# A change to a kernel

A Trainium2 kernel in raw Bass. Each change is traced through the code before it is run; then its result is given, and at the end why.

## The inputs

From the reference program:

~~~python
kernel_name = 'mk_audio_tower_d2_tok_audfeat1024_r4_10583d'
~~~

The reference program's inputs, by name, type and shape:

~~~text
x: float32 [64, 64, 256]
L0_tok_W1: float32 [1024, 256]
L0_tok_b1: float32 [256]
L0_tok_W2: float32 [256, 256]
L0_tok_b2: float32 [256]
L0_attn_w_q: float32 [256, 256]
L0_attn_w_k: float32 [256, 256]
L0_attn_w_v: float32 [256, 256]
L0_attn_w_o: float32 [256, 256]
L0_ffn_w_gate: float32 [256, 8]
L0_ffn_w_expert: float32 [256, 256]
L0_ffn_b_expert: float32 [256]
L1_attn_phazor_real: float32 [256]
L1_attn_phazor_imag: float32 [256]
L1_attn_phazor_init_real: float32 [256]
L1_attn_phazor_init_imag: float32 [256]
L1_attn_last_conv_real: float32 [256]
L1_attn_last_conv_imag: float32 [256]
L1_ffn_Wg: float32 [256, 8]
L1_ffn_W1: float32 [8, 256, 512]
L1_ffn_W2: float32 [8, 256, 512]
L1_ffn_W3: float32 [8, 512, 256]
~~~

## The kernel

This version passes the check below. Parts that the changes do not touch are left out, as marked.

~~~python
from contextlib import ExitStack
import concourse.bass as bass
from concourse import mybir
F32 = mybir.dt.float32
BF16 = mybir.dt.bfloat16
I32 = mybir.dt.int32
ALU = mybir.AluOpType
ACT = mybir.ActivationFunctionType
AX = mybir.AxisListType.X
def audio_tower_kernel(
    nc, x, W1, b1, W2, b2, w_q, w_k, w_v, w_o, w_gate, w_expert, b_expert,
    ph_re, ph_im, pi_re, pi_im, lc_re, lc_im, Wg, M1, M2, M3, out,
):
    P = 128
    B, V, T_IN = x.shape
    DM = W1.shape[1]
    CH = DM // P
    STRIDE = 8
    L = T_IN // STRIDE
# ... lines 20 to 22 left out
    STEPS = TILES // TS
    SB = B // STEPS
    SN = TS * P
    BT = P // L
    NH = 16
    HD = DM // NH
    DBLK = DM // 32
    VW = HD + 1
# ... lines 31 to 33 left out
    HID = M1.shape[2]
# ... lines 35 to 47 left out
    HALVED = [FULL + n for n, kind in enumerate(ORDER) if kind == "T"]
# ... lines 49 to 54 left out
    assert L == 32 and BT == TS and HD == 16 and STEPS == 4 and SLOTS % 2 == 0 and FULL % 2 == 1
# ... lines 56 to 59 left out
    with ExitStack() as ctx:
        def sb(name, shape, dt=F32):
            return ctx.enter_context(nc.sbuf_tensor(name, shape, dt))
        def sem(name):
            return ctx.enter_context(nc.semaphore(name))
        def part(t, lo, n):
            a = t[:]
            if len(a.shape) > 2:
                a = a.rearrange(" ".join(["p"] + [f"d{i}" for i in range(len(a.shape) - 1)]) + " -> p ("
                                + " ".join(f"d{i}" for i in range(len(a.shape) - 1)) + ")")
            return a[:, lo:lo + n]
# ... lines 71 to 92 left out
        M1s = sb("M1s", [P, E, CH, HID])
        M2s = sb("M2s", [P, E, CH, HID])
# ... lines 95 to 102 left out
        xqT = sb("xqT", [P, CH, SN], BF16)
        oq = sb("oq", [P, TS, DM], BF16)
        oqT = sb("oqT", [P, CH, SN], BF16)
# ... lines 106 to 109 left out
        vtok = sb("vtok", [P, TS, NH, VW])
        QT = sb("QT", [P, TS, DBLK, 32])
        KT = sb("KT", [P, TS, DBLK, 64])
        Eb = sb("Eb", [P, 2, NH, 32])
        PT = sb("PT", [P, 2, NH, 32])
        O = [sb(f"O{u}", [P, TS, DM]) for u in range(2)]
        N3 = sb("N3", [P, TS, DM])
        xT3 = sb("xT3", [P, CH * SN])[:]
        RT = sb("RT", [P, CH * SN])[:]
        X4 = [part(m, 0, TS * DM).rearrange("p (t d) -> p t d", t=TS) for m in (Eb, PT, x1, vtok)]
        VX_W = BT * TS * NH * VW
        W1s = part(M1s, VX_W, STRIDE * DM).rearrange("p (r d) -> p r d", r=STRIDE)
        h1T = part(M1s, VX_W + STRIDE * DM, CH * SN).rearrange("p (c n) -> p c n", c=CH)
        xin = part(M3s, 0, 2 * SB * T_IN).rearrange("p (u b t) -> p u b t", u=2, b=SB)
# ... lines 124 to 129 stand in the diff
        wter = PT[:].rearrange("p a h k -> p (a h k)").bitcast(BF16).rearrange("p (w c n) -> p w c n", w=4, c=CH)
        uR = [part(ktok, u * CH * SN, CH * SN) for u in range(2)]
        uI = part(qtok, 0, CH * SN)
        ra = part(N3, 0, 8 * TILES * E).rearrange("p (s t e) -> p s t e", s=8, t=TILES)
        biases = part(N3, 0, 2 * DM).rearrange("p (a d) -> p a d", a=2)
        bias_rest = part(N3, 2 * DM, 2 * DM).rearrange("p (a d) -> p a d", a=2)
        bias_part = part(O[0], 0, 2 * DM).bitcast(BF16).rearrange("p (a b d) -> p a b d", a=2, b=2)
        in_row = [part(m, 0, 2 * TS * P).rearrange("p (k t m) -> p k t m", k=2, t=TS) for m in (xqT, xq, oq, oqT)]
        def slot_tiles(m, lo, n, t):
            return part(m, lo, n * t).bitcast(BF16).rearrange("p (k t a) -> p k t a", k=2, t=t)
        def table_tiles_of(m, lo, n, t):
            return part(m, lo, 2 * n * t).bitcast(BF16).rearrange("p (k t w a) -> p k t w a", k=2, t=t, w=2)
        def gate_tiles(m, lo, n, t):
            return part(m, lo, 3 * n * t).bitcast(BF16).rearrange("p (k t m a) -> p k t m a", k=2, t=t, m=3)
        def cmp_rows(lo, n):
            return part(W2s, lo, n * E).rearrange("p (a e) -> p a e", e=E)
# ... lines 146 to 150 left out
        gate_table = [gate_tiles(W2s, 3 * n0, FULL_EARLY, EARLY), gate_tiles(PT, 0, MORE, FIRST),
# ... lines 152 to 154 left out
        xrow = part(KT, 0, 2 * DM).rearrange("p (u d) -> p u d", u=2)
        xrT = part(KT, 2 * DM, 2 * DM).rearrange("p (u c n) -> p u c n", u=2, c=CH)
        actT = part(KT, 4 * DM, 2 * HID).rearrange("p (u c n) -> p u c n", u=2, c=HC)
        x4T = [m.rearrange("p (c n) -> p c n", c=CH) for m in
               [part(vtok, 0, CH * SN)] * (STEPS - 1) + [part(WT, 0, 2 * CH * SN).bitcast(F32)]]
        N3_of = [N3[:]] * (STEPS - 2) + [part(m, 0, TS * DM).rearrange("p (t d) -> p t d", t=TS) for m in (QT, Eb)]
        sil = part(QT, 0, 2 * HID).rearrange("p (u n) -> p u n", u=2)
        yrow = part(O[0], 0, 4 * DM).rearrange("p (u d) -> p u d", u=4)
        spare_hot = part(Eb, 0, E * HP).bitcast(BF16).rearrange("p (e r) -> p e r", e=E)
        spare_high = part(Eb, E * HP, 2 * E).rearrange("p (k e) -> p k e", k=2)
        spare_used = part(Eb, E * HP + 2 * E, 2 * E).rearrange("p (e h) -> p e h", h=2)
        spare_rank = part(Eb, E * HP + 4 * E, 2 * E)
        spare_free = part(Eb, E * HP + 6 * E, E).bitcast(BF16)
# ... lines 168 to 173 left out
        mx = sb("mx", [P, 2, NH])
        nm1 = sb("nm1", [P, TS])
        rec = sb("rec", [P, TS, NH])
        vec = sb("vec", [P, 6, CH])
        sv = sb("sv", [P, 20, CH])
# ... lines 179 to 183 left out
        r0 = part(tmpT, 0, 8 * TS * E).rearrange("p (s t e) -> p s t e", s=8, t=TS)
# ... lines 185 to 198 left out
        gate_part = sb("gate_part", [P, 3, 2, TILES], BF16)
        gate_slot = sb("gate_slot", [P, SLOTS])
        half_row = sb("half_row", [P, 3, 2, TILES])
        exf = sb("exf", [P, SLOTS])
        exi = sb("exi", [P, SLOTS], I32)
        psum = ctx.enter_context(nc.psum_tensor("psum", [P, 8, 512], F32))
# ... lines 205 to 212 stand in the diff
        d_fetch0, d_fetch1, d_deliver = (sem(n) for n in "d_fetch0 d_fetch1 d_deliver".split())
        v_spare_free, p_spare_rank, v_spare_hot, p_spare = (
            sem(n) for n in "v_spare_free p_spare_rank v_spare_hot p_spare".split())
        d_rows = [sem(f"d_rows{i}") for i in range(STEPS)]
        v_gate_table, v_gate_slot, p_gate_table = (
            sem(n) for n in "v_gate_table v_gate_slot p_gate_table".split())
        g_const, g_pow, g_input_im, g_turned, v_state_re, v_state_im = (
            sem(n) for n in "g_const g_pow g_input_im g_turned v_state_re v_state_im".split())
        g_decay = sem("g_decay")
        v_tile, v_dst, v_ssm_added = (sem(n) for n in "v_tile v_dst v_ssm_added".split())
        v_chain, v_ask, v_batch_in, v_xq_rows, v_batch_att, v_oq_rows = (
            sem(n) for n in "v_chain v_ask v_batch_in v_xq_rows v_batch_att v_oq_rows".split())
        v_att_added, v_norm2, v_scales, v_qk, v_less_max, v_probsT = (
            sem(n) for n in "v_att_added v_norm2 v_scales v_qk v_less_max v_probsT".split())
        v_att_rows, v_abs_sum, v_ternary, v_ssm_out, v_mask = (
            sem(n) for n in "v_att_rows v_abs_sum v_ternary v_ssm_out v_mask".split())
        v_mask2, v_slot_expert, v_exp, v_gated, v_gate_in = (
            sem(n) for n in "v_mask2 v_slot_expert v_exp v_gated v_gate_in".split())
        v_logit_gap, v_norm3_in, v_norm4_in, v_columns_read, v_hot, v_row, v_src = (
            sem(n) for n in "v_logit_gap v_norm3_in v_norm4_in v_columns_read v_hot v_row v_src".split())
        v_kept, v_ffn_added, v_ranked, v_scan_in = (sem(n) for n in "v_kept v_ffn_added v_ranked v_scan_in".split())
        v_norm1_in, v_att_scale, a_norm1, a_att_quant, a_in_quant, a_norm2 = (
            sem(n) for n in "v_norm1_in v_att_scale a_norm1 a_att_quant a_in_quant a_norm2".split())
        p_abs_sum, p_ternaryT, p_layer1, p_layer2, p_batch_in, p_xqT = (
            sem(n) for n in "p_abs_sum p_ternaryT p_layer1 p_layer2 p_batch_in p_xqT".split())
        p_qkv, p_scores, p_values, p_batch_att, p_oqT, p_proj = (
            sem(n) for n in "p_qkv p_scores p_values p_batch_att p_oqT p_proj".split())
        p_norm2T, p_expert, p_places, p_places2, p_norm3T, p_ssm_rows = (
            sem(n) for n in "p_norm2T p_expert p_places p_places2 p_norm3T p_ssm_rows".split())
        p_norm4T, p_logits, p_slotT, p_up_h, p_up_g, p_actT = (
            sem(n) for n in "p_norm4T p_logits p_slotT p_up_h p_up_g p_actT".split())
        p_down, p_table = (
            sem(n) for n in "p_down p_table".split())
        a_norm3, a_norm4, a_ternaryT, a_pad, a_hidden, a_xqT = (
            sem(n) for n in "a_norm3 a_norm4 a_ternaryT a_pad a_hidden a_xqT".split())
        a_qkv, a_exp, a_oqT, a_norm2T, a_norm3T, a_norm4T = (
            sem(n) for n in "a_qkv a_exp a_oqT a_norm2T a_norm3T a_norm4T".split())
        a_pair_gate, a_gate, a_decay, a_slotT, a_silu, a_actT = (
            sem(n) for n in "a_pair_gate a_gate a_decay a_slotT a_silu a_actT".split())
        a_slot_out, a_embed, a_expert, a_k_masked, a_part = (
            sem(n) for n in "a_slot_out a_embed a_expert a_k_masked a_part".split())
        a_sorted, v_biases, a_plane, v_plane, v_weight_scale, a_weights = (
            sem(n) for n in "a_sorted v_biases a_plane v_plane v_weight_scale a_weights".split())
        block = ctx.enter_context(nc.Block())
        def wait(eng, s, n):
            if n > 0:
                eng.wait_ge(s, n)
# ... lines 260 to 269 left out
        LAGS = range(6)
# ... lines 271 to 273 left out
        def _(sp):
            w1_v = W1.rearrange("(v s r) d -> s v r d", s=2, r=STRIDE)
            xv = x.rearrange("b v t -> v b t")
            def load_x(i):
                s_x = (d_x0, d_x1)[i % 2]
                sp.dma_start(xin[0:64, i % 2], xv[:, SB * i:SB * (i + 1), :]).then_inc(s_x, 16)
                sp.dma_start(xin[64:128, i % 2, :, 0:T_IN - STRIDE],
# ... lines 281 to 287 stand in the diff
            sp.dma_start(W2s[:], W2.rearrange("(c p) d -> p c d", p=P)).then_inc(d_w2, 16)
            load_x(1)
            sp.dma_start(WE[:, :, 0:DM], w_expert.rearrange("(c p) d -> p c d", p=P)).then_inc(d_we, 16)
            sp.dma_start(WE[:, :, DM:], w_gate.rearrange("(c p) d -> p c d", p=P)).then_inc(d_we, 16)
            sp.dma_start(Wgs[:], Wg.rearrange("(c p) d -> p c d", p=P)).then_inc(d_we, 16)
            for i in range(2, STEPS):
                sp.wait_ge(a_plane, RH)
                wait(sp, a_sorted, i - 2)
                sp.wait_ge(v_plane, (STRIDE - RH) * (i - 1))
                load_x(i)
            sp.wait_ge(g_const, 19)
            for i in range(STEPS):
                sp.wait_ge(a_qkv, TS * (i + 1))
                if i > 0:
                    sp.wait_ge(p_values, BT * i)
                for b in range(BT):
# ... lines 304 to 316 stand in the diff
            for i in range(STEPS):
                sp.wait_ge(a_norm4, TS * (i + 1))
                sp.dma_start(xs_tiles[:, TS * i:TS * (i + 1), :], X4[i]).then_inc(d_xs[i], 16)
                sp.wait_ge(v_ssm_added, i + 1)
                sp.dma_start(out_tiles[:, TS * i:TS * (i + 1), :], H[:, TS * i:TS * (i + 1), :]).then_inc(d_rows[i], 16)
            sp.wait_ge(d_deliver, delivered(SLOTS - 1))
        @block.gpsimd
        def _(pool):
# ... lines 325 to 341 left out
            gp.affine_select(out=bm, in_=bm, compare_op=ALU.is_ge, fill=0.0, base=0,
                             pattern=[[-L, BT], [0, L]], channel_multiplier=1).then_inc(g_const, 1)
            pool.wait_ge(g_const, 16)
            gp.affine_select(out=bm, in_=bm, compare_op=ALU.is_ge, fill=0.0, base=L - 1,
                             pattern=[[L, BT], [0, L]], channel_multiplier=-1).then_inc(g_const, 1)
            gp.memset(vtok[:], 1.0).then_inc(g_const, 1)
            gp.memset(Vx, 0.0).then_inc(g_const, 1)
# ... lines 349 to 352 left out
            gp.iota(unread[:], pattern=[[0, 1]], base=P, channel_multiplier=1,
                    allow_small_or_imprecise_dtypes=True).then_inc(g_const, 1)
            gp.iota(expert_no[:], pattern=[[1, E]], base=0, channel_multiplier=0,
                    allow_small_or_imprecise_dtypes=True).then_inc(g_const, 1)
            asked = [0]
            def power(dst, src):
# ... lines 359 to 365 stand in the diff
                return a.rearrange("p c (a l) -> p c a l", a=1).to_broadcast([P, CH, SB, L])
            def input_im(i):
                pool.wait_ge(v_scan_in, i + 1)
                wait(pool, v_ssm_out, i)
                gp.tensor_tensor(cbl(uI), cbl(xT3), table(Wi[:]), ALU.mult).then_inc(g_input_im, 1)
# ... lines 371 to 377 left out
            for slot in range(SLOTS_OF_STEPS):
                iA, iB, iC, iD, iN, iS = (step_of(slot, lag) for lag in LAGS)
                if iA == 0:
                    pool.wait_ge(a_decay, 1)
                    gp.memset(RT, 0.0).then_inc(g_decay, 1)
                    pool.wait_ge(g_decay, 1)
                    rt = RT.rearrange("p (c b l) -> p c b l", c=CH, l=L)
# ... lines 385 to 390 stand in the diff
                    power(SD["rsb"][:], SD["bve"][:])
                if iB is not None:
                    power(SB1["rsb"][:], SB1["bve"][:])
                if iN is not None:
                    wait(pool, a_norm3, TS * iN)
                    power(SE["rstd"][:], SE["ve"][:])
# ... lines 397 to 401 left out
                if iD is not None:
                    power(SD["rstd"][:], SD["ve"][:])
# ... lines 404 to 406 left out
            def rstd_norm3(i):
                pool.wait_ge(a_norm3, TS * i)
                power(SE["rstd"][:], SE["ve"][:])
            def rstd_norm4(i):
                wait(pool, a_norm4, TS * i)
                power(SR["rstd"][:], SR["ve"][:])
# ... lines 413 to 416 left out
            power(SD["rsb"][:], SD["bve"][:])
            rstd_norm4(1)
            rstd_norm3(2)
            power(SD["rstd"][:], SD["ve"][:])
# ... lines 421 to 436 left out
            def deliver(j):
# ... lines 438 to 444 left out
                elif j < FULL:
# ... lines 446 to 467 left out
            for j in range(SLOTS):
                split = j - 1 in HALVED
                if split:
# ... lines 471 to 481 left out
                if split:
                    deliver_high(j - 1)
                elif j > 0:
# ... lines 485 to 487 left out
        def _(act):
            a = nc.scalar
            def pad(i):
                act.wait_ge((d_x0, d_x1)[i % 2], 32 * ((i + 1) // 2) + (16 if i % 2 == 0 else 0))
                a.activation(xin[64:128, i % 2, :, T_IN - STRIDE:T_IN],
                             xin[64:128, i % 2, :, T_IN - STRIDE - 1:T_IN - STRIDE].to_broadcast([64, SB, STRIDE]),
                             ACT.Copy).then_inc(a_pad, 1)
            def sort_first():
                act.wait_ge(d_x0, 16)
                a.activation(xr[64:128, 0, :, :, L - 1],
                             xin[0:64, 0, :, T_IN - 1:T_IN].rearrange("p b (r t) -> p r b t", r=1)
                             .to_broadcast([64, STRIDE, SB, 1]).rearrange("p r b t -> p r (b t)"),
                             ACT.Copy).then_inc(a_pad, 1)
                for r in range(RH):
                    a.activation(xr[0:64, 0, r], xin_r[0:64, 0, r], ACT.Copy)
                    a.activation(xr[64:128, 0, r, :, 0:L - 1], xin_r[0:64, 0, r, :, 1:L], ACT.Copy).then_inc(a_plane, 1)
            def sort_x(i):
                act.wait_ge(a_pad, i + 1)
                wait(act, p_layer1, CH * (i - 1))
                a.activation(xr[:, i % 2, 0:RH], xin_r[:, i % 2, 0:RH], ACT.Copy).then_inc(a_sorted, 1)
# ... lines 508 to 510 left out
            act.dma_start(b1c[:], b1.rearrange("(c p) -> p c", p=P), allow_slow_non_contiguous=True).then_inc(d_b, 16)
            act.dma_start(biases[:, 0, :], b2.partition_broadcast(P)).then_inc(d_b, 16)
            act.dma_start(biases[:, 1, :], b_expert.partition_broadcast(P)).then_inc(d_b, 16)
            sort_first()
            act.wait_ge(d_b, 48)
            def exps(i, batches):
                for b in batches:
                    act.wait_ge(v_less_max, BT * i + b + 1)
                    a.activation(Eb[:, b % 2], Eb[:, b % 2], ACT.Exp).then_inc(a_exp, 1)
            def gate_exp(i):
                act.wait_ge(v_gate_in, i + 1)
                a.activation(r0[:, 3], r0[:, 2], ACT.Exp).then_inc(a_gate, 1)
            def norm(S, i, rows, ready, signal):
                act.wait_ge(ready, i + 1)
                for t in range(TS):
                    a.activation(rows[:, t, :], H[:, TS * i + t, :], ACT.Identity, bias=S["am"][:, t:t + 1],
                                 scale=S["rstd"][:, t:t + 1]).then_inc(signal, 1)
# ... lines 528 to 531 left out
            def att_quant(i):
                act.wait_ge(v_att_scale, i + 1)
                for t in range(TS):
                    r = a.activation(O[i % 2][:, t, :], O[i % 2][:, t, :], ACT.Copy, bias=MAGIC,
                                     scale=SD["s"][:, t:t + 1])
                r.then_inc(a_att_quant, 1)
            def norm2_rows(i):
                act.wait_ge(v_norm2, i + 1)
                for t in range(TS):
                    a.activation(O[i % 2][:, t, :], H[:, TS * i + t, :], ACT.Identity, bias=SD["am"][:, t:t + 1],
                                 scale=SD["rstd"][:, t:t + 1]).then_inc(a_norm2, 1)
# ... lines 543 to 550 left out
            def keys_masked(i):
                act.wait_ge(v_qk, i + 1)
                kT = ktok[:, 1, :].rearrange("p (t n k) -> p t n k", t=TS, n=DBLK)
                for h in range(2):
                    r = a.activation(KT[:, :, :, 32 * h:32 * (h + 1)], kT, ACT.Copy, scale=head_mask[:, h:h + 1])
                r.then_inc(a_k_masked, 1)
            for slot in range(SLOTS_OF_STEPS):
                iA, iB, iC, iD, iN, iS = (step_of(slot, lag) for lag in LAGS)
# ... lines 559 to 565 left out
                def hidden(c):
                    act.wait_ge(p_layer1, CH * iA + c + 1)
                    wait(act, p_layer2, TS * iA)
                    a.activation(h1T[:, c, :], bank[6 + c], ACT.Relu, bias=b1c[:, c:c + 1]).then_inc(a_hidden, 1)
                if iA == 0:
                    hidden(0)
                    act.wait_ge(v_weight_scale, 1)
# ... lines 573 to 584 stand in the diff
                    if iC is not None and not together:
                        exps(iC, range(0, 2))
                    hidden(0)
                    if iA + 1 < STEPS:
                        sort_x(iA + 1)
                if iN is not None and not (iN <= 1):
                    gate_exp(iN)
                if together:
# ... lines 593 to 595 left out
                    for t in range(TS):
                        r = a.activation(x1[:, t, :], H[:, TS * iB + t, :], ACT.Identity, bias=nm1[:, t:t + 1],
                                         scale=SB1["rstd"][:, t:t + 1])
                    r.then_inc(a_norm1, 1)
                    att_quant(iD)
                elif iD is not None:
                    att_quant(iD)
                if iN is not None and (iN <= 1):
                    gate_exp(iN)
                if iC is not None and (together or iA is None):
                    exps(iC, range(0, 2))
                if together:
                    act.wait_ge(v_scales, iB + 1)
                    for t in range(TS):
                        r = a.activation(x1[:, t, :], x1[:, t, :], ACT.Copy, bias=MAGIC, scale=SB1["s"][:, t:t + 1])
                    r.then_inc(a_in_quant, 1)
                if iA == 0:
                    for c in range(CH):
                        act.wait_ge(p_ternaryT, c + 1)
                        a.activation(WT[:, c].rearrange("p w d -> p (w d)"), bank[4 + c].bitcast(BF16), ACT.Copy
# ... lines 616 to 629 stand in the diff
                    act.wait_ge(v_scales, iB + 1)
                    wait(act, v_qk, iB)
                    wait(act, d_vp, 16 * BT * TS * iB)
                    if iB == 0:
                        act.wait_ge(g_const, 18)
                    for t in range(TS):
                        act.wait_ge(p_qkv, TS * iB + t + 1)
                        qk = bank[(3, 5)[t % 2]]
                        a.activation(qtok[:, t, :], qk[:, 0:DM], ACT.Copy, scale=SB1["sw"][:, 0, t:t + 1])
                        a.activation(ktok[:, 0, DM * t:DM * (t + 1)], qk[:, DM:2 * DM], ACT.Copy,
                                     scale=SB1["sw"][:, 1, t:t + 1])
                        a.activation(vtok[:, t, :, 0:HD],
                                     bank[(2, 4)[t % 2]][:, 0:DM].rearrange("p (h d) -> p h d", d=HD),
                                     ACT.Copy, scale=SB1["sw"][:, 2, t:t + 1]).then_inc(a_qkv, 1)
                if iA is not None and iA > 0 and iC is None:
                    embed(iA)
                if iC is not None and iN is not None:
                    exps(iC, range(2, BT))
                if iN is not None:
                    wait(act, p_norm3T, iN)
                    norm(SE, iN, N3, v_norm3_in, a_norm3)
                    act.wait_ge(p_norm3T, iN + 1)
                    wait(act, v_state_re, iN)
                    wait(act, g_input_im, iN)
# ... lines 654 to 669 left out
            def table_rows(n):
                act.wait_ge(v_hot, n + 1)
                a.activation(tables[n][:, :, :, 1, :], in_slot[n], ACT.Copy, scale=row_p[:, 0:1]).then_inc(a_part, 1)
            def gap_exp(n, ts):
                act.wait_ge(v_logit_gap, n)
                a.activation(rs[:, 4, ts], rs[:, 3, ts], ACT.Exp).then_inc(a_pair_gate, 1)
            gate_exp(2)
            act.wait_ge(v_probsT, BT * STEPS)
            norm(SR, 0, X4[0], v_norm4_in, a_norm4)
            act.wait_ge(d_vp, 16 * BT * TS * STEPS)
            norm4_columns(0)
            att_quant(STEPS - 1)
            act.wait_ge(p_values, BT * STEPS)
# ... lines 683 to 685 left out
            act.wait_ge(p_scores, BT * STEPS)
# ... lines 687 to 699 left out
            def last_norm3_columns():
                act.wait_ge(p_norm3T, STEPS)
                act.wait_ge(v_columns_read, 1)
                for c in range(CH):
                    r = a.activation(xT3[:, SN * c:SN * (c + 1)], bank[(1, 7)[c]], ACT.Copy)
# ... lines 705 to 723 left out
            def slot_out(j):
# ... lines 725 to 732 left out
                a.activation(yrow[:, j % 4, :], bank[6][:, 0:DM], ACT.Copy, scale=gate_slot[:, COLUMN[j]:COLUMN[j] + 1]
# ... lines 734 to 770 left out
        def _(dve):
# ... lines 772 to 781 left out
                asked[0] += 1
                ins.then_inc(v_ask, 1)
            def answered(later=0):
                dve.wait_ge(g_pow, asked[0] - later)
            def sort_first():
                dve.wait_ge(d_x0, 16)
# ... lines 788 to 797 stand in the diff
            ln(v.tensor_reduce(head_sum[:], ident[:].rearrange("p (b d) -> p b d", d=HD), AX, ALU.add))
            own()
            ln(v.tensor_reduce(head_mask[:], head_sum[:].rearrange("p (n h) -> p h n", h=2), AX, ALU.add))
            dve.wait_ge(d_att, 64)
            v.tensor_reduce(wsum[:], wraw, AX, ALU.add, apply_absolute_value=True).then_inc(v_abs_sum, 1)
            dve.wait_ge(d_vec, 96)
            pr, pim = vec[:, 0, :], vec[:, 1, :]
            t = [sv[:, k, :] for k in range(20)]
# ... lines 806 to 810 left out
            v.tensor_tensor(t[5], t[5], t[6], ALU.add).then_inc(v_exp, 1)
# ... lines 812 to 814 left out
            dve.wait_ge(d_b, 48)
            hi, mid = bias_part[:, 0], bias_part[:, 1]
            ln(v.tensor_copy(hi, biases))
# ... lines 818 to 820 left out
            ln(v.tensor_tensor(bias_rest, biases, hi, ALU.subtract))
# ... lines 822 to 824 left out
            ln(v.tensor_scalar(bias3[:], hi, ident[:, 0:1], None, ALU.mult))
# ... lines 826 to 839 left out
            ln(v.tensor_tensor(t[14], t[12], t[12], ALU.mult))
            ln(v.tensor_tensor(t[15], t[13], t[13], ALU.mult))
            own()
            ask(v.tensor_tensor(t[2], t[14], t[15], ALU.add))
            dve.wait_ge(a_weights, 1)
            allw = wraw.rearrange("p w n -> p (w n)")
# ... lines 846 to 852 stand in the diff
                ln(v.memset(CT[:, :, 0:1], 1.0))
                ln(v.memset(ST[:, :, 0:1], 0.0))
                ln(v.tensor_tensor(CT[:, :, 1:2], one(t[12]), one(t[3]), ALU.mult))
                ln(v.tensor_tensor(ST[:, :, 1:2], one(t[13]), one(t[3]), ALU.mult))
                own()
                n = 1
# ... lines 859 to 890 left out
                dve.wait_ge(a_decay, 1)
                ln(v.tensor_tensor(t[18], t[14], t[4], ALU.mult))
                ln(v.scalar_tensor_tensor(t[19], t[16], -1.0, t[4], ALU.mult, ALU.mult))
            def norm_stats(S, rows, written=None):
                read = []
                for t_ in range(TS):
                    if written is not None and t_ < TS - 1:
                        own(written[t_])
                    elif written is not None:
# ... lines 900 to 923 left out
            def score_rows(b):
                return bank[b % 2].rearrange("p (h k) -> p h k", k=32)
            def row_max(i, b):
                dve.wait_ge(p_scores, BT * i + b + 1)
                return ln(v.tensor_reduce(mx[:, b % 2, :], score_rows(b), AX, ALU.max))
# ... lines 929 to 934 stand in the diff
                less_max(i, b, row_max(i, b))
            def minus_max_pair(i, b):
                found = [row_max(i, b), row_max(i, b + 1)]
                less_max(i, b, found[0])
# ... lines 939 to 946 stand in the diff
            def best(logits, m, tie, oh, s1_, s2_):
                ln(v.tensor_reduce(m, logits, AX, ALU.max))
                own()
                chosen(logits, m, tie, oh, s1_, s2_)
            def chosen(logits, m, tie, oh, s1_, s2_):
# ... lines 952 to 1112 left out
            def qk_turned(i):
                dve.wait_ge(a_qkv, TS * (i + 1))
                wait(dve, p_scores, BT * i)
# ... lines 1116 to 1120 left out
            def att_rows(i):
                dve.wait_ge(p_values, BT * (i + 1))
                wait(dve, p_norm2T, i - 1)
                HB = NH // 4
                rows = [bank[2 + k][:, 0:HB * TS * VW].rearrange("p (h t n) -> p h t n", h=HB, t=TS)
                        for k in range(4)]
                recs = [rec[:, :, HB * k:HB * (k + 1)].rearrange("p t (h a) -> p h t a", a=1) for k in range(4)]
                sums = [ln(v.reciprocal(recs[k], rows[k][:, :, :, HD:VW])) for k in range(4)]
                for k in range(4):
                    own(sums[k])
                    r = v.tensor_tensor(O[i % 2][:, :, HB * HD * k:HB * HD * (k + 1)].rearrange("p t (h d) -> p h t d", d=HD),
                                        rows[k][:, :, :, 0:HD], recs[k].to_broadcast([P, HB, TS, HD]), ALU.mult)
                r.then_inc(v_att_rows, 1)
                dve.wait_ge(v_att_rows, i + 1)
            for slot in range(SLOTS_OF_STEPS):
                iA, iB, iC, iD, iN, iS = (step_of(slot, lag) for lag in LAGS)
                if iD is not None:
                    Oi = O[iD % 2]
# ... lines 1139 to 1144 stand in the diff
                        own()
                        v.tensor_tensor(SB1["bs"][:, 0, :], SB1["bs"][:, 1, :], SB1["rstd"][:], ALU.mult
                                        ).then_inc(v_batch_in, 1)
                if iN is not None and not (iN <= 1):
                    top_expert(iN)
                together = iB is not None and iD is not None
# ... lines 1151 to 1154 left out
                elif iB is not None:
                    batch_var()
                if iN is not None and (iN <= 1):
                    dve.wait_ge(g_const, 23)
                    top_expert(iN)
                if iC is not None:
                    minus_max_pair(iC, 0)
# ... lines 1162 to 1188 left out
                if iN is not None:
                    expert_added(iN, bank[6])
                if iS is not None:
                    if iS == 0:
                        dve.wait_ge(a_k_masked, STEPS)
                        dve.wait_ge(g_decay, 1 + CH)
                    state_re(iS)
                if iC is not None:
# ... lines 1197 to 1221 stand in the diff
                    qk_turned(iB)
                if iC == STEPS - 1:
                    state_turn(0)
                    state_re(1)
                if iC is not None and not values_first:
                    att_rows(iC)
                    att_stats(iC)
# ... lines 1229 to 1619 left out
        def _(pe):
            mm = nc.tensor.matmul
            tr = nc.tensor.transpose
            def keep_busy(n, z):
                for _ in range(n):
                    mm(z, ident_b[:], bias3[:].rearrange("p a d -> p (a d)"), start=True, stop=True)
            def layer1(i, c, lo=0, hi=STRIDE):
                if c == 0 and lo == 0:
                    if i == 0:
                        pe.wait_ge(d_w1, 32)
                        pe.wait_ge(a_pad, 1)
                    wait(pe, a_embed, i)
                order = list(range(RH, STRIDE)) + list(range(RH))
                for n, r in list(enumerate(order))[lo:hi]:
# ... lines 1634 to 1639 stand in the diff
                    last = mm(bank[6 + c], W1s[:, r, P * c:P * (c + 1)],
                              xr[:, i % 2, r].rearrange("p b l -> p (b l)"),
                              start=(n == 0), stop=(n == STRIDE - 1))
                if hi == STRIDE:
                    last.then_inc(p_layer1, 1)
            def layer2(i):
                pe.wait_ge(a_hidden, CH * (i + 1))
                if i == 0:
                    pe.wait_ge(d_w2, 16)
# ... lines 1649 to 1654 left out
            def scores(i, slot, batches):
# ... lines 1656 to 1658 left out
                for b in batches:
                    wait(pe, v_less_max, BT * i + b - 1)
# ... lines 1661 to 1666 left out
            def values(i, slot, batches):
                pe.wait_ge(d_vp, 16 * BT * TS * (i + 1))
                if slot < STEPS:
                    pe.wait_ge(a_xqT, slot)
                    pe.wait_ge(v_xq_rows, slot)
                    wait(pe, a_oqT, done(slot, D_LAG))
                else:
                    wait(pe, a_qkv, TS * done(slot, B_LAG))
                pe.wait_ge(v_probsT, BT * i + batches[-1] + 1)
                for h in range(NH):
# ... lines 1677 to 1683 stand in the diff
                for t in range(TS):
                    for c in range(CH):
                        last = tr(z[t // 2][:, DM * (t % 2) + P * c:DM * (t % 2) + P * (c + 1)],
                                  uR[i % 2][:, SN * c + P * t:SN * c + P * (t + 1)], ident[:])
                last.then_inc(p_ssm_rows, 1)
            def norm3_columns(i, z):
# ... lines 1690 to 1723 left out
            def att_columns(i):
                pe.wait_ge(v_oq_rows, i + 1)
                for c in range(CH):
                    for t in range(TS):
                        last = tr(bank[3].bitcast(BF16)[:, SN * c + P * t:SN * c + P * (t + 1)],
# ... lines 1729 to 1759 left out
            def in_columns(i):
# ... lines 1761 to 1763 left out
                for c in range(CH):
                    for t in range(TS):
                        last = tr(bank[4].bitcast(BF16)[:, SN * c + P * t:SN * c + P * (t + 1)],
# ... lines 1767 to 1787 left out
            layer1(0, 0)
            layer1(0, 1, 0, 2)
            pe.wait_ge(v_abs_sum, 1)
            mm(bank[2][:, 0:4], ones[:], wsum[:], start=True, stop=True).then_inc(p_abs_sum, 1)
            layer1(0, 1, 2)
            layer2(0)
            pe.wait_ge(v_ternary, 1)
            for c in range(CH):
                for w in range(4):
                    for o in range(CH):
# ... lines 1798 to 1809 stand in the diff
            scores(0, 2, range(0, 2))
            layer1(2, 0, 3, 6)
            batch_mean_in(1, 2)
            layer1(2, 0, 6)
            scores(0, 2, range(2, BT))
# ... lines 1815 to 1823 stand in the diff
            pe.wait_ge(a_qkv, TS * 2)
            att_mean(0)
            layer1(3, 0, 5)
            scores(1, 3, range(0, 2))
            layer1(3, 1, 0, 2)
            batch_mean_in(2, 3)
            layer1(3, 1, 2, 5)
            scores(1, 3, range(2, BT))
            layer1(3, 1, 5, 7)
            att_columns(0)
            layer1(3, 1, 7)
# ... lines 1835 to 1845 stand in the diff
            pe.wait_ge(a_qkv, TS * 3)
            att_mean(1)
            pe.wait_ge(d_we, 48)
            pe.wait_ge(a_embed, STEPS)
            expert_rows(0)
            for slot in range(STEPS, SLOTS_OF_STEPS):
                iA, iB, iC, iD, iN, iS = (step_of(slot, lag) for lag in LAGS)
                if iN is not None and not (iN <= 1):
# ... lines 1854 to 1860 stand in the diff
                    places0(iN, bank[6])
                if iC is not None:
                    scores(iC, slot, range(2, BT))
                if iD is not None:
                    att_columns(iD)
                if iB is not None:
# ... lines 1867 to 1873 left out
                if iC is not None:
                    values(iC, slot, range(0, 2))
                if iN is not None:
                    wait(pe, v_less_max, BT * done(slot, C_LAG))
                    wait(pe, a_norm2T, done(slot - 1, D_LAG))
                    norm3_columns(iN, bank[0:2])
                if iC is not None:
                    values(iC, slot, range(2, BT))
                if iD is not None:
                    wait(pe, v_less_max, BT * done(slot, C_LAG))
# ... lines 1884 to 1886 left out
                    if iC == 2:
                        pe.wait_ge(a_expert, TS * iD)
                        keep_busy(6, bank[7])
# ... lines 1890 to 1892 left out
            def places2(n, lo, hi, counted, z):
                pe.wait_ge(v_mask2, n + 1)
                w = hi - lo + counted
# ... lines 1896 to 1935 left out
            keep_busy(10, bank[2])
            pe.wait_ge(v_ssm_added, 1)
            keep_busy(10, bank[2])
# ... lines 1939 to 1944 left out
            keep_busy(4, bank[2])
            logits(0, bank[2])
            keep_busy(12, bank[7])
# ... lines 1948 to 1953 left out
            keep_busy(8, bank[4])
# ... lines 1955 to 1958 left out
            keep_busy(4, bank[6])
            expert_rows(last, range(0, 1))
            keep_busy(4, bank[7])
# ... lines 1962 to 1966 left out
            pe.wait_ge(d_moe, 32)
# ... lines 1968 to 1984 left out
            def slot_up(j, u):
                parts = experts(j)
                pe.wait_ge(a_slotT, j + 1)
                for w, z, signal in ((M1s, bank[2], p_up_h), (M2s, bank[3], p_up_g)):
# ... lines 1989 to 2071 left out
            keep_busy(6, bank[2])
# ... lines 2073 to 2106 left out
~~~

## The check

Each version is built for the chip and then run in the instruction-level simulator with its race detector on. The run must end, and the outputs must be finite and agree with the reference within bounds. A version can fail by a data race, a semaphore race, a deadlock, NaN or inf, wrong values, a read of memory that it has not written, or a refusal by the build. The simulator fills memory that was never written with NaN and refuses most reads of bytes that still belong to an earlier tile.

## Change 1, to the kernel above

~~~diff
--- before.py
+++ after.py
@@ -124,6 +124,9 @@
         xr = part(M2s, 0, 2 * STRIDE * SN).rearrange("p (u r b l) -> p u r b l", u=2, r=STRIDE, b=SB)
         xin_r = xin.rearrange("p u b (l r) -> p u r b l", r=STRIDE)
         RH = 3
+        spare_probs = part(M1s, VX_W + STRIDE * DM + CH * SN, NH * 32).rearrange("p (h k) -> p h k", k=32)
+        def probs_of(i, b):
+            return (PT[:, 0], PT[:, 1], spare_probs, Eb[:, 0])[b] if i < 2 else PT[:, b % 2]
         Vx = part(M1s, 0, BT * TS * NH * VW).rearrange("p (b t h n) -> p b t h n", b=BT, t=TS, h=NH)
         xT = part(x1, 0, CH * SN).rearrange("p (c n) -> p c n", c=CH)
         wraw = part(KT, 0, 4 * CH * DM).rearrange("p (w n) -> p w n", w=4)
@@ -205,8 +208,8 @@
         bank = [psum[:, i, :] for i in range(8)]
         def banks(i):
             return psum[:, i:i + 2, :].rearrange("p a b -> p (a b)")
-        d_w1, d_x0, d_x1, d_w2, d_b, d_att = (
-            sem(n) for n in "d_w1 d_x0 d_x1 d_w2 d_b d_att".split())
+        d_w1, d_w1_rest, d_x0, d_x1, d_w2, d_b, d_att = (
+            sem(n) for n in "d_w1 d_w1_rest d_x0 d_x1 d_w2 d_b d_att".split())
         d_we, d_vec, d_moe, d_m3, d_vp = (
             sem(n) for n in "d_we d_vec d_moe d_m3 d_vp".split())
         d_xs = [sem(f"d_xs{i}") for i in range(STEPS)]
@@ -281,7 +284,9 @@
                              xv[:, SB * i:SB * (i + 1), STRIDE:T_IN]).then_inc(s_x, 16)
             sp.dma_start(xin[0:64, 0], xv[:, 0:SB, :]).then_inc(d_x0, 16)
             for s in range(2):
-                sp.dma_start(W1s[64 * s:64 * s + 64], w1_v[s]).then_inc(d_w1, 16)
+                sp.dma_start(W1s[64 * s:64 * s + 64, RH:STRIDE], w1_v[s][:, RH:STRIDE]).then_inc(d_w1, 16)
+            for s in range(2):
+                sp.dma_start(W1s[64 * s:64 * s + 64, 0:RH], w1_v[s][:, 0:RH]).then_inc(d_w1_rest, 16)
             for n, w in enumerate((w_q, w_k, w_v, w_o)):
                 sp.dma_start(wraw[:, n, :].rearrange("p (c i) -> p c i", c=CH),
                              w.rearrange("(c p) i -> p c i", p=P)).then_inc(d_att, 16)
@@ -304,13 +309,13 @@
                     for t in range(TS):
                         sp.dma_start(Vx[32 * t:32 * t + 32, b, t].rearrange("k h n -> k (h n)"),
                                      vtok[32 * b:32 * b + 32, t].rearrange("k h n -> k (h n)")).then_inc(d_vp, 16)
-                if i == 1:
+                if i == 2:
+                    sp.wait_ge(p_layer1, CH * STEPS)
+                    sp.dma_start(M2s[:], M2.rearrange("e (c p) h -> p e c h", p=P)).then_inc(d_moe, 16)
+                if i == 3:
                     sp.wait_ge(a_sorted, STEPS - 1)
                     sp.wait_ge(v_plane, (STRIDE - RH) * STEPS)
                     sp.dma_start(M3s[:], M3.rearrange("e (c p) d -> p e c d", p=P)).then_inc(d_m3, 16)
-                if i == 2:
-                    sp.wait_ge(p_layer1, CH * STEPS)
-                    sp.dma_start(M2s[:], M2.rearrange("e (c p) h -> p e c h", p=P)).then_inc(d_moe, 16)
             sp.wait_ge(p_values, BT * STEPS)
             sp.wait_ge(p_layer2, TS * STEPS)
             sp.dma_start(M1s[:], M1.rearrange("e (c p) h -> p e c h", p=P)).then_inc(d_moe, 16)
@@ -359,7 +364,6 @@
                 asked[0] += 1
                 pool.wait_ge(v_ask, asked[0])
                 gp.tensor_tensor(dst, src, mhalf[:, 0:src.shape[-1]], ALU.pow).then_inc(g_pow, 1)
-            power(sv[:, 3, :], sv[:, 2, :])
             def cbl(u):
                 return u.rearrange("p (c b l) -> p c b l", c=CH, l=L)
             def table(a):
@@ -385,6 +389,7 @@
                     for c in range(CH):
                         gp.tensor_scalar(rt[:, c, :, 1:L], rt[:, c, :, 1:L], sv[:, 4, c:c + 1], None, ALU.add
                                          ).then_inc(g_decay, 1)
+                    power(sv[:, 3, :], sv[:, 2, :])
                 if iB is not None:
                     power(SB1["rstd"][:], SB1["ve"][:])
                 if iD is not None:
@@ -573,12 +578,12 @@
                     for w in range(4):
                         r = a.activation(wraw[:, w, :], wraw[:, w, :], ACT.Copy, bias=MAGIC, scale=wmi[:, w:w + 1])
                     r.then_inc(a_weights, 1)
+                    act.wait_ge(v_exp, 1)
+                    a.activation(sv[:, 4, :], sv[:, 5, :], ACT.Exp, scale=-1.0).then_inc(a_decay, 1)
                     hidden(1)
                     pad(1)
                     embed(0)
                     sort_x(1)
-                    act.wait_ge(v_exp, 1)
-                    a.activation(sv[:, 4, :], sv[:, 5, :], ACT.Exp, scale=-1.0).then_inc(a_decay, 1)
                 elif iA is not None:
                     if iA + 1 < STEPS:
                         pad(iA + 1)
@@ -616,14 +621,17 @@
                                      ).then_inc(a_ternaryT, 1)
                 if iD is not None:
                     att_columns(iD)
+                if iA == STEPS - 1:
+                    hidden(1)
+                    exps(iC, range(2, BT))
                 if iB is not None:
                     act.wait_ge(p_xqT, iB + 1)
                     wait(act, p_qkv, TS * iB)
                     a.activation(xqT[:].rearrange("p c n -> p (c n)"), bank[4].bitcast(BF16), ACT.Copy).then_inc(a_xqT, 1)
-                if iA is not None and iA > 0:
+                if iC is not None and iA == STEPS - 2:
+                    exps(iC, range(2, BT))
+                if iA is not None and 0 < iA < STEPS - 1:
                     hidden(1)
-                if iC is not None and iN is None:
-                    exps(iC, range(2, BT))
                 if iA is not None and iC is not None:
                     embed(iA)
                 if iB is not None:
@@ -788,10 +796,10 @@
                 for r in range(RH, STRIDE):
                     v.tensor_copy(xr[0:64, 0, r], xin_r[0:64, 0, r])
                     v.tensor_copy(xr[64:128, 0, r, :, 0:L - 1], xin_r[0:64, 0, r, :, 1:L]).then_inc(v_plane, 1)
-            def sort_x(i):
+            def sort_x(i, lo=RH, hi=STRIDE):
                 dve.wait_ge(a_pad, i + 1)
                 wait(dve, p_layer1, CH * (i - 1))
-                for r in range(RH, STRIDE):
+                for r in range(lo, hi):
                     v.tensor_copy(xr[:, i % 2, r], xin_r[:, i % 2, r]).then_inc(v_plane, 1)
             sort_first()
             dve.wait_ge(g_const, 16)
@@ -846,7 +854,7 @@
             ln(v.tensor_scalar(allw, allw, MAGIC, 1.0, ALU.subtract, ALU.min))
             own()
             v.tensor_scalar(wter.rearrange("p w c n -> p (w c n)"), allw, -1.0, None, ALU.max).then_inc(v_ternary, 1)
-            sort_x(1)
+            sort_x(1, RH, STRIDE - 1)
             one = lambda a_: a_.rearrange("p (c a) -> p c a", a=1)
             def ssm_tables():
                 answered()
@@ -929,6 +937,8 @@
             def less_max(i, b, found):
                 own(found)
                 wait(dve, v_probsT, BT * i + b - 1)
+                if b == 0:
+                    wait(dve, p_values, BT * min(i, 2))
                 m = mx[:, b % 2, :].rearrange("p (h a) -> p h a", a=1).to_broadcast([P, NH, 32])
                 v.tensor_tensor(Eb[:, b % 2], score_rows(b), m, ALU.subtract).then_inc(v_less_max, 1)
             def minus_max(i, b):
@@ -939,8 +949,13 @@
                 less_max(i, b + 1, found[1])
             def turn(i, b):
                 dve.wait_ge(a_exp, BT * i + b + 1)
-                wait(dve, p_values, BT * i + b - 1)
-                v.transpose(PT[:, b % 2].rearrange("p h k -> p (h k)"), Eb[:, b % 2].rearrange("p h k -> p (h k)")
+                if i < 2:
+                    wait(dve, p_values, BT * i)
+                    if b == BT - 1:
+                        dve.wait_ge(v_probsT, BT * i + b)
+                else:
+                    dve.wait_ge(p_values, BT * i + max(0, b - 1))
+                v.transpose(probs_of(i, b).rearrange("p h k -> p (h k)"), Eb[:, b % 2].rearrange("p h k -> p (h k)")
                             ).then_inc(v_probsT, 1)
             te = lambda a_: a_.rearrange("p (t a) -> p t a", a=1).to_broadcast([P, a_.shape[-1], E])
             rw = lambda n_: rank_w[:].rearrange("p (a e) -> p a e", a=1).to_broadcast([P, n_, E])
@@ -1139,6 +1154,8 @@
                 if iB is not None:
                     if iB < 2:
                         in_stats(iB)
+                    if iB == 0:
+                        sort_x(1, STRIDE - 1, STRIDE)
                     def batch_var():
                         answered()
                         ln(v.tensor_tensor(SB1["bs"][:, 1, :], SB1["mv"][:, :, 1], SB1["rstd"][:], ALU.mult))
@@ -1197,25 +1214,34 @@
                     turn(iC, 0)
                     turn(iC, 1)
                     minus_max_pair(iC, 2)
-                if iA is not None and 0 < iA < STEPS - 1:
+                if iA is not None and iC is not None and iA + 1 < STEPS:
+                    sort_x(iA + 1, RH, RH + 2)
+                    turn(iC, 2)
+                    turn(iC, 3)
+                    sort_x(iA + 1, RH + 2, STRIDE)
+                elif iA is not None and 0 < iA < STEPS - 1:
                     sort_x(iA + 1)
                 if iB == 0:
                     ssm_tables()
                 if iN is not None:
                     answered()
                     minus_mean(SE, v_norm3_in)
+                values_first = iA is not None and iC is not None
+                if iA == STEPS - 1:
+                    turn(iC, 2)
+                    turn(iC, 3)
                 if iD is not None:
                     att_added(iD)
                 if iS is not None:
                     state_im(iS)
-                if iC is not None:
+                if iC is not None and iA is None:
                     turn(iC, 2)
                     turn(iC, 3)
+                if values_first:
+                    att_rows(iC)
                 if iD is not None:
                     att_norm2(iD)
-                values_first = iA is not None and iC is not None
                 if values_first:
-                    att_rows(iC)
                     att_stats(iC)
                     in_stats(iB + 1)
                 if iB is not None:
@@ -1634,6 +1660,7 @@
                     if c == 0 and r >= RH:
                         pe.wait_ge(v_plane, (STRIDE - RH) * i + r - RH + 1)
                     elif c == 0 and i == 0:
+                        pe.wait_ge(d_w1_rest, 32)
                         pe.wait_ge(a_plane, r + 1)
                     elif c == 0 and r == 0:
                         pe.wait_ge(a_sorted, i)
@@ -1677,7 +1704,7 @@
                     w = TS * VW
                     for b in batches:
                         last = mm(bank[2 + h // 4][32 * b:32 * b + 32, w * (h % 4):w * (h % 4 + 1)],
-                                  PT[:, b % 2, h, :], Vx[:, b, :, h, :], start=True, stop=True)
+                                  probs_of(i, b)[:, h, :], Vx[:, b, :, h, :], start=True, stop=True)
                 last.then_inc(p_values, len(batches))
             def state_rows(i, z):
                 pe.wait_ge(v_ssm_out, i + 1)
@@ -1798,12 +1825,12 @@
                         last = tr(bank[4 + c].bitcast(BF16)[:, DM * w + P * o:DM * w + P * (o + 1)],
                                   wter[:, w, o, P * c:P * (c + 1)], ident_b[:])
                 last.then_inc(p_ternaryT, 1)
-            layer1(1, 0, 0, 4)
+            layer1(1, 0, 0, 5)
             batch_mean_in(0, 1)
-            layer1(1, 0, 4)
-            layer1(1, 1, 0, 3)
+            layer1(1, 0, 5)
+            layer1(1, 1, 0, 4)
             in_columns(0)
-            layer1(1, 1, 3)
+            layer1(1, 1, 4)
             qkv(0, 1)
             layer2(1)
             layer1(2, 0, 0, 3)
@@ -1815,9 +1842,8 @@
             layer1(2, 1, 0, 2)
             in_columns(1)
             layer1(2, 1, 2)
-            values(0, 2, range(0, 2))
+            values(0, 2, range(0, BT))
             layer2(2)
-            values(0, 2, range(2, BT))
             qkv(1, 2)
             layer1(3, 0, 0, 5)
             pe.wait_ge(v_att_rows, 1)
@@ -1835,11 +1861,11 @@
             in_columns(2)
             pe.wait_ge(a_hidden, CH * STEPS)
             att_proj(0)
-            values(1, 3, range(0, 2))
+            pe.wait_ge(v_less_max, BT * 2)
+            keep_busy(3, bank[0])
+            values(1, 3, range(0, BT))
             pe.wait_ge(v_att_added, 1)
             layer2(3)
-            values(1, 3, range(2, BT))
-            keep_busy(5, bank[0])
             qkv(2, 3)
             wait(pe, v_less_max, BT * done(3, C_LAG))
             norm2_columns(0)
@@ -1854,7 +1880,7 @@
                     places0(iN, bank[6])
                 if iB is not None:
                     batch_mean_in(iB, slot)
-                    keep_busy(6, bank[0])
+                    keep_busy(8, bank[0])
                 if iC is not None:
                     scores(iC, slot, range(0, 2))
                 if iN is not None and (iN <= 1):
~~~

### Trace

1. The hunks in order.
 - `spare_probs` (M1s) and `probs_of` (PT, M1s, Eb).
 - New semaphore `d_w1_rest`; the W1 load becomes four DMAs.
 - M2s still loads at i == 2; M3s moves from i == 1 to i == 3.
 - Pool's first `power` moves after the decay ops; ScalarE's `a_decay` moves before `hidden(1)`.
 - ScalarE reorders `hidden(1)` and `exps` in slots 2 and 3.
 - `sort_x` gets bounds; plane 7 of sort 1 moves to slot 1.
 - `less_max` and `turn` get new waits.
 - VectorE moves the turns and `att_rows`.
 - PE waits on `d_w1_rest`, reads `probs_of`, issues `values` for all batches at once in slots 2 and 3, and moves one of its `keep_busy` calls.

2. Does `spare_probs` fit and stay clear of its neighbours? With SB=4, L=32, TS=BT=4, NH=16, DM=256 and VW=17: VX_W = 4*4*16*17 = 4352, W1s takes 2048 and h1T takes 1024, so it starts at 7424 and ends at 7936. M2s has M1s's shape and already holds `2 * STRIDE * SN` = 8192 elements, so M1s has at least 8192. The M1 DMA waits for `p_values` 16, after every reader. It closes.

3. The W1 split. `order` is 3,4,5,6,7,0,1,2. Planes 3 to 7 follow `d_w1` 32, the full count of their two DMAs. Before r=0 with c=0, i=0, PE takes the `elif` and waits for `d_w1_rest` 32. All c=1 matmuls follow on the same queue, because `layer1(0, 0)` is issued whole. No plane is read before its load.

4. SP. M2s aliases xr; its DMA still follows `p_layer1` 8. M3s aliases xin; at i == 3 it waits for `a_sorted` 3 and `v_plane` 20, as before. Only the time changes.

5. Can the moved power deadlock? Pool waits for `a_decay` 1. ScalarE waits for `v_exp` right after `a_weights`. VectorE issues `v_exp` before its ask and before its own wait on `a_weights`, so nothing circles. The moved power is still Pool's first, so `asked` still pairs with the first VectorE ask; `ssm_tables` calls `answered()` only in slot 1. Act's `hidden(1)` then needs only `p_layer1` 2.

6. Plane 7 of input 1. `v_plane` is 5 after `sort_first`, 9 after `sort_x(1, 3, 7)`, 10 after slot 1's call. `layer1(1, 0, 0, 5)` reaches r=7 and waits for 10. Does that call need something later on PE? It follows `in_stats(0)`, which needs H rows from `embed(0)`, hence `layer2(0)`, issued earlier; its own wait is `a_pad` 2, from `pad(1)`. The body of `in_stats` is left out, but `v_batch_in`, which feeds `batch_mean_in`, comes later in the printed code. `load_x(3)` waits for `v_plane` 10, so xin's half 1 is not overwritten early.

7. Overwrites of Eb[:, 0] and PT. For i=0, `turn(0,0..2)` write PT0, PT1 and the spare; `turn(0,3)` reads Eb1 and writes Eb0. `turn(0,2)` reads Eb0: the added wait `v_probsT` 3 orders this. The Trainium skill on VectorE warns that its drain is no visibility fence.
 For i=1, `less_max(1,0)` writes Eb0 after `p_values` 4, which comes from the matmuls that read Eb0, and these waited for `v_probsT` 4. Its older wait is only 3, but the new one covers the write. `turn(1,*)` waits for `p_values` 4 before overwriting PT or the spare.
 For i=2, `less_max(2,0)` and `turn(2,0)` wait for 8. `turn(2,2)` and `turn(2,3)` wait for 9 and 10; `values(2, slot, range(0, 2))` brings the count from 8 to 10, and the PT halves they overwrite were read in it. For i=3, `turn(3,0)` waits for 12.

8. Slot 2 for a cycle. VectorE: `sort_x(3, 3, 5)` needs `a_pad` 4 and `p_layer1` 4. `pad(3)` opens the ScalarE slot and `layer1(1, ...)` is complete. `turn(0,2)` needs `a_exp` 3. ScalarE runs `exps(0, 2..3)` after copying xqT, whose `in_columns(1)` precedes `values(0)` on PE. `values(0)` needs `v_probsT` 4, `a_xqT` 2 and `d_vp`, all obtainable. `layer2(2)` needs `hidden(1)`, which follows `exps` and does not need `values`. The last three planes of input 3 follow the turns; `layer1(3, ...)` comes after `values(0)`. No cycle.

9. Slot 3. ScalarE does `att_columns(0)`, `hidden(1)` (p_layer1 8), then `exps(1, 2..3)`, then waits for `p_xqT` 3. PE has issued `layer1(3, 1, 7)` and `scores(1, 3, 2..)` before `in_columns(2)`. VectorE turns 2 and 3, then `att_added(0)`, then `att_rows(1)` waits for `p_values` 8. PE does `att_proj(0)`, waits for `v_less_max` 8, and issues `values(1)`, which needs `v_probsT` 8 and `a_xqT` 3; neither follows `att_rows`. `layer2(3)` then waits for `v_att_added` 1, also before `att_rows`. No cycle.
 `att_rows(1)` writes O[1] while `att_norm2(0)` serves O[0], so the swap shares no output.

10. Does `keep_busy(3, bank[0])` destroy live PSUM, now that it precedes `v_att_added`? The last bank 0 scores are b=2, read by `less_max(1,2)`, and `v_less_max` 8 covers b=3 too. `att_proj`'s bank is left out. It follows the `a_hidden` 8 wait, the release of banks 6 and 7, and no printed wait there would free bank 0 for it; the printed lines give no conflict. The Trainium skill on PSUM makes bank × quadrant the collision unit, and the `v_less_max` 8 wait keeps VectorE's reader out. The later `keep_busy(8, ...)` uses the same bank and place.

11. Coverage of `exps`: batches 2 and 3 of i=0 come from `iA == STEPS - 2`, of i=1 from `iA == STEPS - 1`, and later ones from the `iN is not None` branch, each once. `hidden(1)` also runs once per step. Turns 2 and 3 run in slot 2's branch, slot 3's branch, then `iA is None`. Sorts 2 and 3 run once each.

12. No hunk leaves a fault. The riskiest access is Eb[:, 0] holding probabilities for PE; `wait(dve, p_values, BT * min(i, 2))` closes it. Remaining doubt lies in omitted bodies such as `att_proj` and `layer2`. The forecast is a pass.

Verdict before the run: it passes the check (chance of passing: 84 in 100).

### Result

The version passed the check. It also gave the right result on a Trainium2 chip.

## Why change 1 passed

A near version failed with a semaphore race:

~~~text
SemaphoreRace: PE (I-3048) waits for semaphore $100 d_w1 >= 32, which can be met by SP (I-53) (incremented it to 16), SP (I-54) (incremented it to 32) and also by SP (I-55) (incremented it to 48), SP (I-56) (incremented it to 64): on hardware the wait may pass after either.
~~~

From that version to this one:

~~~diff
--- before.py
+++ after.py
@@ -209,6 +209,6 @@
         def banks(i):
             return psum[:, i:i + 2, :].rearrange("p a b -> p (a b)")
-        d_w1, d_x0, d_x1, d_w2, d_b, d_att = (
-            sem(n) for n in "d_w1 d_x0 d_x1 d_w2 d_b d_att".split())
+        d_w1, d_w1_rest, d_x0, d_x1, d_w2, d_b, d_att = (
+            sem(n) for n in "d_w1 d_w1_rest d_x0 d_x1 d_w2 d_b d_att".split())
         d_we, d_vec, d_moe, d_m3, d_vp = (
             sem(n) for n in "d_we d_vec d_moe d_m3 d_vp".split())
@@ -287,5 +287,5 @@
                 sp.dma_start(W1s[64 * s:64 * s + 64, RH:STRIDE], w1_v[s][:, RH:STRIDE]).then_inc(d_w1, 16)
             for s in range(2):
-                sp.dma_start(W1s[64 * s:64 * s + 64, 0:RH], w1_v[s][:, 0:RH]).then_inc(d_w1, 16)
+                sp.dma_start(W1s[64 * s:64 * s + 64, 0:RH], w1_v[s][:, 0:RH]).then_inc(d_w1_rest, 16)
             for n, w in enumerate((w_q, w_k, w_v, w_o)):
                 sp.dma_start(wraw[:, n, :].rearrange("p (c i) -> p c i", c=CH),
@@ -1661,5 +1661,5 @@
                         pe.wait_ge(v_plane, (STRIDE - RH) * i + r - RH + 1)
                     elif c == 0 and i == 0:
-                        pe.wait_ge(d_w1, 64)
+                        pe.wait_ge(d_w1_rest, 32)
                         pe.wait_ge(a_plane, r + 1)
                     elif c == 0 and r == 0:
~~~

The change loads W1 in four DMAs, two for planes 3 to 7 and two for planes 0 to 2. PE waits `pe.wait_ge(d_w1, 32)` before its first `layer1` matmul, and that wait must mean that the first two DMAs have landed.

In this version only those two increment `d_w1`, 16 each, so 32 is their whole total. The other two increment `d_w1_rest`, and PE waits for 32 on it before plane 0, ahead of every read of planes 0 to 2.

The near version put all four on `d_w1` and waited for 32 and then 64. Its message names PE (I-3048), waiting for `d_w1 >= 32`, and SP (I-53) to (I-56), which count to 16, 32, 48 and 64. The later pair can meet the wait. The Trainium skill on DMA says that a DMA's engines finish independently, and that a shared semaphore can reach a count through another DMA's early completions. PE could then read planes 3 to 7 before they land. The rule comes from the message and agrees with that page. The near version on a chip: not run.

The borrowed buffer is the other risk: `wait(dve, p_values, BT * min(i, 2))` holds `less_max(1, 0)` until `values` has read `Eb[:, 0]`, and `turn` waits for `v_probsT` 3 before batch 3 is written there.

The trace in hindsight. The forecast was right. Step 3 decided it: `d_w1` 32 is the full count of the two DMAs for planes 3 to 7, and the rest have `d_w1_rest`. It did not spell out the race that a single semaphore would bring. Step 7 closed the reuse of `Eb[:, 0]`. Step 2 gives SB as 4, which is false: `xr` splits SN = 512 columns into SB batches of L = 32, so SB is 16. No size in that step uses SB, so its offsets stand. Steps 6, 9 and 10 touched left-out bodies, `in_stats`, `att_proj` and `layer2`; the simulator pass settles the doubt about them for the check, and the chip run gave the right result.

To carry over. When one load is split so that a consumer can start on its first part, check that no DMA of a later part increments the semaphore of the early wait, unless it is ordered after that wait or after the increments that the wait counts, since otherwise a partial total on a shared semaphore does not say which DMAs have landed.
